# Two-layer graph network on layer-normalised node features with a residual output

A Trainium2 kernel in raw Bass, and a series of changes to it. Each change is traced through the code, then its result is given.

The kernel normalises `x` tile by tile, applies Relu and transposes the result into `HT` as a high and a low F32R part, so that each product of features and weights becomes three matmuls. The edge lists become the count matrix `AT`: 32-wide windows of edge rows are loaded, turned into one-hot tiles on the vector engine and multiplied on the tensor engine, with a fallback branch when the counts do not add up to `E`. Stage one forms `y1` in twenty half-width tiles, five before the counting and the rest interleaved with it, in the order that `stage1_order` gives to the tensor, scalar and sync streams. Layer one then sums `ws1` products, `AT` times `y1` and `b1`, and layer two does the same with `ws2` and `wn2` and adds `x` and `b2`. Each engine runs its own instruction stream, and named semaphores order every buffer, PSUM bank and DMA.

## The inputs

The reference program's inputs, by name, type and shape:

~~~text
x: float32 [1250, 1024]
src: int32 [41250]
dst: int32 [41250]
L0_gnn_Ws1: float32 [1024, 1024]
L0_gnn_Wn1: float32 [1024, 1024]
L0_gnn_b1: float32 [1024]
L0_gnn_Ws2: float32 [1024, 1024]
L0_gnn_Wn2: float32 [1024, 1024]
L0_gnn_b2: float32 [1024]
~~~

## The kernel

This version passes the check below.

~~~python
import concourse.bass as bass
from concourse import mybir
from contextlib import ExitStack
F32 = mybir.dt.float32
F32R = mybir.dt.float32r
F16 = mybir.dt.float16
I32 = mybir.dt.int32
ALU = mybir.AluOpType
ACT = mybir.ActivationFunctionType
P = 128
N = 1250
D = 1024
E = 41250
KF = D // P
NT = -(-N // P)
LAST = N - (NT - 1) * P
NPAD = NT * P
HALF = D // 2
HI, LO = 0, 1
PRODUCTS = ((HI, HI), (HI, LO), (LO, HI))
CH = ((0, 418), (418, 416), (834, 416))
WIN = 32
NW = NPAD // WIN
WPT = P // WIN
ROW = 10
EROWS = E // ROW
CAP = P * ROW
SAMPLE = 3
EP = 125
EPP = E // EP
RPP = EPP // ROW
NSAMP = RPP // SAMPLE
SLOTS = 8
EPS = 1e-5
EXACT = 4096
EARLY = 5
def up(size):
    return -(-size // 32) * 32
def rows_of(t):
    return LAST if t == NT - 1 else P
def stage1_order():
    order = []
    for g in range(NT // 2):
        tiles = [i for i in range(EARLY + 3 * g, EARLY + 3 * g + 3) if i < 2 * NT - 1]
        units = [("y1", i, k) for i in tiles for k in range(KF)]
        for n in (2 * g, 2 * g + 1):
            mine = units[len(units) * (n % 2) // 2:len(units) * (n % 2 + 1) // 2]
            for c in range(6):
                order += mine[len(mine) * c // 6:len(mine) * (c + 1) // 6]
                if c < 5:
                    order += [("count", n, 2 * c), ("count", n, 2 * c + 1)]
            if n < NT - 1:
                order.append(("turn", n))
    last = [("y1", 2 * NT - 1, k) for k in (5, 6, 7, 0, 1, 2, 3, 4)]
    return order + last[:3] + [("turn", NT - 1)] + last[3:6] + [("check",)] + last[6:]
def stage1_order_of(*kinds):
    events = stage1_order()
    for p, event in enumerate(events):
        ends = event[0] != "y1" or ("y1", event[1]) not in [e[:2] for e in events[p + 1:]]
        if event[0] in kinds and ends and event[:1] + event[2:] not in [("count", s) for s in range(ROW - 1)]:
            yield event
def gnn_kernel(nc, x, src, dst, ws1, wn1, b1, ws2, wn2, b2, out):
    edge_rows = nc.dram_tensor("edge_rows", (EROWS + P + 3, 2 * ROW), F32, kind="Internal").ap()
    y1_dram = nc.dram_tensor("y1_dram", (N, D), F32, kind="Internal").ap()
    ctx = ExitStack()
    with ctx:
        base = up(nc.sbuf_base)
        def at(name, shape, dt, offset):
            return nc.alloc_sbuf_tensor_at(name, shape, dt, offset=base + offset)
        def sem(name):
            return ctx.enter_context(nc.semaphore(name))
        AT0 = 2 * KF * N * 4
        R0 = AT0 + NT * NPAD * 4
        W0 = R0 + 2 * HALF * 4 * NT
        HT = at("HT", [P, 2, KF, N], F32R, 0)
        AT = at("AT", [P, NT, NPAD], F32R, AT0)
        xin = at("xin", [P, NT, D], F32, AT0)
        hbuf = at("hbuf", [P, 2, D], F32, AT0 + NT * D * 4)
        W = at("W", [P, KF, 2, HALF], F32R, W0)
        W_raw = at("W_raw", [P, KF, 2, HALF], F32, W0)
        o = R0
        onehot_src = at("onehot_src", [P, SLOTS, N], F16, o); o += up(SLOTS * N * 2)
        iota_f16 = at("iota_f16", [P, N], F16, o); o += up(N * 2)
        DST0 = o
        onehot_dst = at("onehot_dst", [P, WPT * ROW, WIN], F16, o); o += up(WPT * ROW * WIN * 2)
        window_edges = at("window_edges", [P, NW, 2 * ROW], F32, o); o += up(NW * 2 * ROW * 4)
        A_rows = at("A_rows", [P, N], F32, o); o += up(N * 4)
        A_cols = at("A_cols", [P, NT, P], F32, o); o += up(NT * P * 4)
        ident = at("ident", [P, P], F32, o); o += up(P * 4)
        assert o <= W0, o - W0
        o = W0 + KF * 2 * HALF * 4
        y1_out = at("y1_out", [P, 2, HALF], F32, o); o += up(2 * HALF * 4)
        edges = at("edges", [EP, RPP, 2, ROW], F32, o); o += up(EPP * 2 * 4)
        C0 = o
        edge_ints = at("edge_ints", [EP, 2, EPP], I32, R0)
        pad_row = at("pad_row", [P, 2 * ROW], F32, R0 + up(2 * EPP * 4))
        h1T = at("h1T", [P, KF, N], F32, R0)
        ST0 = W0 + 5 * 2 * HALF * 4
        W_st = at("W_st", [P, 2, KF, P], F32R, ST0)
        W_st_raw = at("W_st_raw", [P, 2, KF, P], F32, ST0)
        y_st = at("y_st", [P, 2, NT, P], F32R, ST0 + 2 * D * 4)
        y_st_raw = at("y_st_raw", [P, 2, NT, P], F32, ST0 + 2 * D * 4)
        y2 = at("y2", [P, NT, 2, HALF], F32R, R0)
        x_out = at("x_out", [P, 2, HALF], F32, W0 + KF * 2 * HALF * 4)
        b2_sb = at("b2_sb", [P, HALF], F32, W0 + KF * 2 * HALF * 4 + 2 * HALF * 4)
        o = max(C0, ST0 + 2 * D * 4 + 2 * NPAD * 4)
        b1_sb = at("b1_sb", [P, KF], F32, o); o += up(KF * 4)
        stats = at("stats", [P, 2, 2, 6], F32, o); o += up(2 * 2 * 6 * 4)
        mv = at("mv", [P, 2, 2], F32, o); o += 32
        iota32 = at("iota32", [P, WIN], F32, o); o += up(WIN * 4)
        degree = at("degree", [P, NT], F32, o); o += 64
        check = at("check", [P, 2], F32, o); o += 32
        ones = at("ones", [P, 1], F32, o); o += 32
        norm = at("norm", [P, 2, 2], F32, o); o += 32
        unused = at("unused", [P, 8], F32, o); o += 32
        minus_half = at("minus_half", [P, 1], F32, o); o += 32
        flags_f = at("flags_f", [P, 4], F32, o); o += 32
        flags = at("flags", [1, 2], I32, o); o += 32
        early = AT0 + (NT + 2) * D * 4
        samples = at("samples", [EP, NW], F32, early)
        row_f = at("row_f", [1, NW], F32, early + NW * 4)
        row_i = at("row_i", [1, NW], I32, early + 2 * NW * 4)
        win_start = at("win_start", [P, NW], F32, early + 3 * NW * 4)
        any_dst = at("any_dst", [P, 2, P], F16, DST0)
        zeros = at("zeros", [P, P], F16, DST0 + 2 * P * 2)
        assert base + o <= nc.sbuf_usable_end, (base + o, nc.sbuf_usable_end)
        PS = ctx.enter_context(nc.psum_tensor("PS", [P, 8, 512], F32))
        PSF = PS[:, :, :].rearrange("p b n -> p (b n)")
        x_in = sem("x_in"); edges_in = sem("edges_in"); consts_in = sem("consts_in"); b2_in = sem("b2_in")
        x_in_t = [sem(f"x_in_{t}") for t in range(NT)]
        setup = sem("setup"); pool_self = sem("pool_self"); dve_self = sem("dve_self"); act_self = sem("act_self")
        edges_cast = sem("edges_cast"); rows_saved = sem("rows_saved"); sampled = sem("sampled")
        counted = sem("counted"); row_found = sem("row_found"); windows_in = [sem(f"windows_in_{a}") for a in range(NT)]; rebased = sem("rebased")
        var_ready = sem("var_ready"); norm_self = sem("norm_self"); norm_ready = sem("norm_ready"); h_ready = sem("h_ready"); h_turned = sem("h_turned"); ht_hi = sem("ht_hi"); ht_lo = sem("ht_lo")
        w_raw = [sem(f"w_raw_{k}") for k in range(KF)]
        w_hi = sem("w_hi"); w_lo = sem("w_lo"); w_used = sem("w_used")
        dst_ready = sem("dst_ready")
        src_ready = sem("src_ready"); src_free = sem("src_free")
        counts_saved = sem("counts_saved")
        turned = sem("turned"); cols_ready = sem("cols_ready"); at_written = sem("at_written")
        y1_done = sem("y1_done"); y1_freed = sem("y1_freed"); y1_saved = [sem(f"y1_saved_{i}") for i in range(2)]
        check_ready = sem("check_ready"); check_summed = sem("check_summed"); flags_ready = sem("flags_ready")
        g_ready = sem("g_ready"); g_free = sem("g_free"); g_counts = sem("g_counts"); g_saved = sem("g_saved")
        g_turned = sem("g_turned"); g_cols = sem("g_cols"); g_written = sem("g_written"); g_self = sem("g_self")
        wst_in = sem("wst_in"); wst_hi = sem("wst_hi"); wst_lo = sem("wst_lo"); wst_used = sem("wst_used")
        yst_in = sem("yst_in"); yst_hi = sem("yst_hi"); yst_lo = sem("yst_lo")
        h1_done = sem("h1_done"); h1_freed = sem("h1_freed"); h1_hi = sem("h1_hi"); h1_lo = sem("h1_lo")
        tile_done = sem("tile_done"); y2_hi = sem("y2_hi"); tile_freed = sem("tile_freed")
        x2_in = [sem(f"x2_in_{i}") for i in range(2)]; x2_biased = sem("x2_biased")
        out_saved = [sem(f"out_saved_{i}") for i in range(2)]
        RING34 = (6, 7, 0, 1)
        BR1, Y1_BANKS = 4, 4
        ACH = ((0, 512), (512, 512), (1024, N - 1024))
        CHBANK = ((0, 1, 2), (3, 4, 5))
        block = ctx.enter_context(nc.Block())
        @block.sync
        def _(sp):
            sp.dma_start(edge_ints[:, 0, :], src.rearrange("(p e) -> p e", p=EP)).then_inc(edges_in, 16)
            sp.dma_start(edge_ints[:, 1, :], dst.rearrange("(p e) -> p e", p=EP)).then_inc(edges_in, 16)
            def load_x_tile(t):
                r = rows_of(t)
                sp.dma_start(xin[:r, t, :], x[t * P:t * P + r, :]).then_inc(x_in_t[t], 16)
            for t in range(3):
                load_x_tile(t)
            sp.wait_ge(setup, 1)
            sp.dma_start(edge_rows[EROWS:EROWS + P, :], pad_row[:, :]).then_inc(rows_saved, 16)
            sp.wait_ge(edges_cast, 2)
            sp.dma_start(edge_rows[0:EROWS, :].rearrange("(p r) c -> p (r c)", p=EP),
                         edges[:, :, :, :].rearrange("p r a c -> p (r a c)")).then_inc(rows_saved, 16)
            def slab_used(use, k):
                if k == KF - 1 and use == 0:
                    sp.wait_ge(y1_done, NT)
                elif k == KF - 1 and use % 2 == 0:
                    sp.wait_ge(tile_done, use // 2 * 2 * NT - NT)
                else:
                    sp.wait_ge(w_used, sum((KF - 1, KF - 1, KF - 1, KF, KF - 1, KF)[:use]) + k + 1)
            def load_w(m, half, k):
                sp.dma_start(W_raw[:, k, LO, :],
                             m[k * P:(k + 1) * P, half * HALF:(half + 1) * HALF]).then_inc(w_raw[k], 16)
            for t in range(3, NT):
                if 2 * (t - 3) < KF:
                    load_w(wn1, 0, 2 * (t - 3))
                    load_w(wn1, 0, 2 * (t - 3) + 1)
                load_x_tile(t)
            with nc.allow_non_contiguous_dma("4 KB bias as a column for each feature tile"):
                sp.dma_start(b1_sb[:, :], b1.rearrange("(k p) -> p k", p=P)).then_inc(consts_in, 16)
            sp.wait_ge(rows_saved, 32)
            sp.wait_ge(row_found, 1)
            for a in range(NT):
                with sp.Fori(a * WPT, (a + 1) * WPT) as w:
                    r = sp.value_load(row_i[0:1, bass.ds(w, 1)], min_val=0, max_val=EROWS)
                    sp.dma_start(window_edges[:, bass.ds(w, 1), :],
                                 edge_rows[bass.ds(r, P), :].unsqueeze(1)).then_inc(windows_in[a], 16)
            def save_y1(i):
                (half, t), r = divmod(i, NT), rows_of(i % NT)
                sp.wait_ge(y1_freed, Y1_BANKS + i + 1)
                sp.dma_start(y1_dram[t * P:t * P + r, half * HALF:(half + 1) * HALF],
                             y1_out[:r, i % 2, :]).then_inc(y1_saved[i % 2], 16)
            for i in range(EARLY):
                save_y1(i)
            for what, n, *step in stage1_order_of("y1", "turn"):
                if what == "turn":
                    sp.wait_ge(cols_ready, 2 * (n + 1) + 1)
                    sp.dma_start(AT[:, 0:NT - 1, n * P:(n + 1) * P].bitcast(F32), A_cols[:, 0:NT - 1, :]).then_inc(at_written, 16)
                    sp.dma_start(AT[:LAST, NT - 1, n * P:(n + 1) * P].bitcast(F32), A_cols[:LAST, NT - 1, :]).then_inc(at_written, 16)
                else:
                    if n == NT - 1:
                        for k in range(KF):
                            slab_used(0, k)
                            load_w(wn1, 1, k)
                    save_y1(n)
            sp.wait_ge(flags_ready, 1)
            redo = sp.value_load(flags[0:1, 0:1], min_val=0, max_val=1)
            with sp.If(redo != 0):
                sp.wait_ge(at_written, NT * 32)
                for t in range(NT):
                    sp.wait_ge(g_cols, 2 * t + 3)
                    sp.dma_start(AT[:, 0:NT - 1, t * P:(t + 1) * P].bitcast(F32), A_cols[:, 0:NT - 1, :]).then_inc(g_written, 16)
                    sp.dma_start(AT[:LAST, NT - 1, t * P:(t + 1) * P].bitcast(F32), A_cols[:LAST, NT - 1, :]).then_inc(g_written, 16)
                    sp.wait_ge(g_written, 32 * t + 32)
            sp.wait_ge(w_used, KF - 1 + 3)
            for j in range(KF):
                if j:
                    sp.wait_ge(wst_used, j)
                sp.dma_start(W_st_raw[:, LO, :, :],
                             ws1[:, j * P:(j + 1) * P].rearrange("(k p) c -> p k c", p=P)).then_inc(wst_in, 16)
                sp.wait_ge(y1_saved[0], NT * 16)
                sp.wait_ge(y1_saved[1], NT * 16)
                if j:
                    sp.wait_ge(h1_done, j)
                sp.dma_start(y_st_raw[:, LO, 0:NT - 1, :],
                             y1_dram[0:(NT - 1) * P, j * P:(j + 1) * P].rearrange("(s p) c -> p s c", p=P)).then_inc(yst_in, 16)
                sp.dma_start(y_st_raw[:LAST, LO, NT - 1, :],
                             y1_dram[(NT - 1) * P:N, j * P:(j + 1) * P]).then_inc(yst_in, 16)
            sp.wait_ge(h1_done, KF - 1)
            for k in range(KF):
                if k == 5:
                    sp.wait_ge(wst_used, KF)
                if k == 7:
                    sp.wait_ge(h1_done, KF)
                load_w(wn2, 0, k)
            def load_x(t, half, r, n):
                if n >= 2:
                    sp.wait_ge(out_saved[n % 2], 16 * (n // 2))
                sp.dma_start(x_out[:r, n % 2, :],
                             x[t * P:t * P + r, half * HALF:(half + 1) * HALF]).then_inc(x2_in[n % 2], 16)
            for half in range(2):
                if half:
                    sp.wait_ge(x2_biased, NT)
                else:
                    sp.wait_ge(h1_done, KF)
                sp.dma_start(b2_sb[:, :], b2[half * HALF:(half + 1) * HALF].partition_broadcast(P)).then_inc(b2_in, 16)
                for k in range(KF):
                    slab_used(2 + 2 * half, k)
                    load_w(ws2, half, k)
                for t in range(NT):
                    n = half * NT + t
                    load_x(t, half, rows_of(t), n)
                    if t == NT - 1 and half == 0:
                        for k in range(KF):
                            slab_used(3, k)
                            load_w(wn2, 1, k)
                    if t:
                        r = rows_of(t - 1)
                        sp.wait_ge(tile_freed, 4 + 2 * NT * half + NT + t)
                        sp.dma_start(out[(t - 1) * P:(t - 1) * P + r, half * HALF:(half + 1) * HALF],
                                     x_out[:r, (n - 1) % 2, :]).then_inc(out_saved[(n - 1) % 2], 16)
                sp.wait_ge(tile_freed, 4 + 2 * NT * (half + 1))
                sp.dma_start(out[(NT - 1) * P:N, half * HALF:(half + 1) * HALF],
                             x_out[:LAST, (NT - 1) % 2, :]).then_inc(out_saved[(NT - 1) % 2], 16)
            for i in range(2):
                sp.wait_ge(out_saved[i], NT * 16)
        @block.gpsimd
        def _(pool):
            nc.gpsimd.memset(pad_row[:, :], -1.0).then_inc(setup, 1)
            nc.gpsimd.iota(win_start[:, :], pattern=[[WIN, NW]], base=0, channel_multiplier=0,
                           allow_small_or_imprecise_dtypes=True).then_inc(setup, 1)
            nc.gpsimd.memset(unused[:, 0:1], 0.0).then_inc(cols_ready, 1)
            nc.gpsimd.memset(unused[:, 1:2], 0.0).then_inc(g_cols, 1)
            nc.gpsimd.memset(unused[:, 2:3], 0.0).then_inc(y1_freed, Y1_BANKS)
            nc.gpsimd.memset(unused[:, 3:4], 0.0).then_inc(h1_freed, 3 + 1)
            nc.gpsimd.memset(unused[:, 4:5], 0.0).then_inc(tile_freed, 4)
            nc.gpsimd.memset(ident[:, :], 0.0).then_inc(pool_self, 1)
            pool.wait_ge(pool_self, 1)
            nc.gpsimd.affine_select(out=ident[:, :], in_=ident[:, :], compare_op=ALU.not_equal, fill=1.0,
                                    base=0, pattern=[[-1, P]], channel_multiplier=1).then_inc(setup, 1)
            nc.gpsimd.memset(ones[:, :], 1.0).then_inc(setup, 1)
            nc.gpsimd.memset(minus_half[:, :], -0.5).then_inc(pool_self, 1)
            pool.wait_ge(pool_self, 2)
            nc.gpsimd.iota(iota32[:, :], pattern=[[1, WIN]], base=0, channel_multiplier=0,
                           allow_small_or_imprecise_dtypes=True).then_inc(pool_self, 1)
            nc.gpsimd.iota(iota_f16[:, :], pattern=[[1, N]], base=0, channel_multiplier=0,
                           allow_small_or_imprecise_dtypes=True).then_inc(src_free, SLOTS)
            def w_low(n, k):
                pool.wait_ge(w_hi, n + 1)
                nc.gpsimd.tensor_tensor(W[:, k, LO, :], W_raw[:, k, LO, :], W[:, k, HI, :].bitcast(F32),
                                        ALU.subtract).then_inc(w_lo, 1)
            for t in range(NT):
                r, m = rows_of(t), mv[:rows_of(t), t % 2, :]
                pool.wait_ge(var_ready, t + 1)
                nc.gpsimd.tensor_scalar(m[:, 1:2], m[:, 1:2], EPS, None, ALU.add)
                nc.gpsimd.tensor_scalar(m[:, 0:1], m[:, 0:1], -1.0, None, ALU.mult).then_inc(norm_self, 1)
                pool.wait_ge(norm_self, 2 * t + 1)
                if t >= 2:
                    pool.wait_ge(h_ready, t - 1)
                nc.gpsimd.tensor_tensor(norm[:r, t % 2, 1:2], m[:, 1:2], minus_half[:r, :], ALU.pow).then_inc(norm_self, 1)
                pool.wait_ge(norm_self, 2 * t + 2)
                nc.gpsimd.tensor_tensor(norm[:r, t % 2, 0:1], m[:, 0:1], norm[:r, t % 2, 1:2], ALU.mult).then_inc(norm_ready, 1)
                if 2 * t < KF:
                    w_low(2 * t, 2 * t)
                    w_low(2 * t + 1, 2 * t + 1)
            for a in range(NT):
                pool.wait_ge(windows_in[a], WPT * 16)
                tile_edges = window_edges[:, a * WPT:(a + 1) * WPT, ROW:]
                nc.gpsimd.tensor_tensor(tile_edges, tile_edges,
                                        win_start[:, a * WPT:(a + 1) * WPT].unsqueeze(2).to_broadcast([P, WPT, ROW]),
                                        ALU.subtract).then_inc(rebased, 1)
            for k in range(KF):
                w_low(KF + k, k)
            for k in range(KF):
                w_low(2 * KF + k, k)
            n = 3 * KF
            for half in range(2):
                for k in range(KF):
                    w_low(n, k)
                    n += 1
                pool.wait_ge(b2_in, 16 * (half + 1))
                for t in range(NT):
                    i, r = half * NT + t, rows_of(t)
                    pool.wait_ge(x2_in[i % 2], 16 * (i // 2 + 1))
                    nc.gpsimd.tensor_tensor(x_out[:r, i % 2, :], x_out[:r, i % 2, :], b2_sb[:r, :],
                                            ALU.add).then_inc(x2_biased, 1)
                if half == 0:
                    for k in range(KF):
                        w_low(n, k)
                        n += 1
        @block.scalar
        def _(act):
            def w_high(n, k):
                act.wait_ge(w_raw[k], 16 * (n // KF + 1))
                nc.scalar.activation(W[:, k, HI, :], W_raw[:, k, LO, :], ACT.Copy).then_inc(w_hi, 1)
            def save_y1(i):
                r = rows_of(i % NT)
                act.wait_ge(y1_done, i + 1)
                if i >= 2:
                    act.wait_ge(y1_saved[i % 2], 16 * (i // 2))
                nc.scalar.activation(y1_out[:r, i % 2, :], PS[:r, BR1 + i % Y1_BANKS, :], ACT.Copy).then_inc(y1_freed, 1)
            def transposed_high(t):
                r, b = rows_of(t), 2 * (t % 2)
                act.wait_ge(h_turned, t + 1)
                nc.scalar.activation(HT[:, HI, :, t * P:t * P + r],
                                     PSF[:, b * 512:b * 512 + D].rearrange("p (k c) -> p k c", k=KF)[:, :, 0:r],
                                     ACT.Copy).then_inc(ht_hi, 1)
            for t in range(NT):
                r = rows_of(t)
                act.wait_ge(x_in_t[t], 16)
                act.wait_ge(norm_ready, t + 1)
                if t >= 2:
                    act.wait_ge(h_turned, t - 1)
                nc.scalar.activation(hbuf[:r, t % 2, :], xin[:r, t, :], ACT.Relu, bias=norm[:r, t % 2, 0:1],
                                     scale=norm[:r, t % 2, 1:2]).then_inc(h_ready, 1)
                if 2 * t < KF:
                    w_high(2 * t, 2 * t)
                    w_high(2 * t + 1, 2 * t + 1)
                if t:
                    transposed_high(t - 1)
                if t in (6, 8):
                    save_y1((t - 6) // 2)
            transposed_high(NT - 1)
            for i in range(2, EARLY):
                save_y1(i)
            for what, n, *step in stage1_order_of("y1", "count", "turn"):
                if what == "count":
                    act.wait_ge(src_free, SLOTS + (n + 1) * WPT * ROW)
                    if n:
                        act.wait_ge(turned, n)
                    nc.scalar.activation(A_rows[:, :], PSF[:, 0:N], ACT.Copy,
                                         accum_out=degree[:, n:n + 1]).then_inc(counts_saved, 1)
                elif what == "turn":
                    act.wait_ge(turned, n + 1)
                    if n:
                        act.wait_ge(at_written, 32 * n)
                    nc.scalar.activation(A_cols[:, 0:NT - 1, :],
                                         PSF[:, 0:(NT - 1) * P].rearrange("p (s c) -> p s c", s=NT - 1), ACT.Copy).then_inc(cols_ready, 1)
                    nc.scalar.activation(A_cols[:LAST, NT - 1, :], PSF[:LAST, (NT - 1) * P:NT * P], ACT.Copy).then_inc(cols_ready, 1)
                else:
                    if n == NT - 1:
                        for k in range(KF):
                            w_high(KF + k, k)
                    save_y1(n)
            act.wait_ge(flags_ready, 1)
            redo = act.value_load(flags[0:1, 0:1], min_val=0, max_val=1)
            with act.If(redo != 0):
                act.wait_ge(at_written, 32 * NT)
                for t in range(NT):
                    act.wait_ge(g_counts, t + 1)
                    nc.scalar.activation(A_rows[:, :], PSF[:, 0:N], ACT.Copy).then_inc(g_saved, 1)
                    act.wait_ge(g_turned, t + 1)
                    if t:
                        act.wait_ge(g_written, 32 * t)
                    nc.scalar.activation(A_cols[:, 0:NT - 1, :],
                                         PSF[:, 0:(NT - 1) * P].rearrange("p (s c) -> p s c", s=NT - 1), ACT.Copy).then_inc(g_cols, 1)
                    nc.scalar.activation(A_cols[:LAST, NT - 1, :], PSF[:LAST, (NT - 1) * P:NT * P], ACT.Copy).then_inc(g_cols, 1)
                act.wait_ge(g_written, 32 * NT)
            def stationary_high(j):
                act.wait_ge(wst_in, 16 * j + 16)
                nc.scalar.activation(W_st[:, HI, :, :], W_st_raw[:, LO, :, :], ACT.Copy).then_inc(wst_hi, 1)
                act.wait_ge(yst_in, 32 * j + 32)
                nc.scalar.activation(y_st[:, HI, 0:NT - 1, :], y_st_raw[:, LO, 0:NT - 1, :], ACT.Copy).then_inc(yst_hi, 1)
                nc.scalar.activation(y_st[:LAST, HI, NT - 1, :], y_st_raw[:LAST, LO, NT - 1, :], ACT.Copy).then_inc(yst_hi, 1)
            def h1_save(j, parity):
                act.wait_ge(h1_done, j + 1)
                for c, (o_, w_) in enumerate(CH):
                    nc.scalar.activation(h1T[:, bass.ds(j, 1), o_:o_ + w_], PS[:, CHBANK[parity][c], 0:w_].unsqueeze(1),
                                         ACT.Identity, bias=b1_sb[:, bass.ds(j, 1)]).then_inc(h1_freed, 1)
            act.wait_ge(consts_in, 16)
            stationary_high(0)
            act.wait_ge(at_written, 32 * NT)
            with act.Fori(0, KF // 2 - 1) as q:
                for parity in range(2):
                    stationary_high(2 * q + parity + 1)
                    h1_save(2 * q + parity, parity)
            stationary_high(KF - 1)
            h1_save(KF - 2, 0)
            act.wait_ge(wst_used, KF)
            act.wait_ge(h1_freed, 1 + 3 * KF)
            for k in range(KF - 1):
                nc.scalar.activation(HT[:, HI, k, :], h1T[:, k, :], ACT.Copy).then_inc(h1_hi, 1)
            for k in range(5):
                w_high(2 * KF + k, k)
            act.wait_ge(h1_done, KF)
            for c, (o_, w_) in enumerate(CH):
                nc.scalar.activation(HT[:, HI, KF - 1, o_:o_ + w_], PS[:, CHBANK[1][c], 0:w_],
                                     ACT.Identity, bias=b1_sb[:, KF - 1:KF]).then_inc(h1_hi, 1)
            for k in range(5, KF):
                w_high(2 * KF + k, k)
            n = 3 * KF
            for half in range(2):
                for t in range(NT):
                    if t == NT - 1:
                        for k in range(KF):
                            w_high(n, k)
                            n += 1
                    r, i = rows_of(t), 2 * NT * half + t
                    act.wait_ge(tile_done, i + 1)
                    nc.scalar.activation(y2[:r, t, HI, :], PS[:r, RING34[i % 4], :], ACT.Copy).then_inc(y2_hi, 1)
                if half == 0:
                    for k in range(KF):
                        w_high(n, k)
                        n += 1
        @block.vector
        def _(dve):
            count = [0]
            def chain(ins):
                ins.then_inc(dve_self, 1)
                count[0] += 1
                dve.wait_ge(dve_self, count[0])
            dve.wait_ge(edges_in, 32)
            for a in range(2):
                nc.vector.tensor_copy(edges[:, :, a, :], edge_ints[:, a, :].rearrange("p (r c) -> p r c", c=ROW)).then_inc(edges_cast, 1)
            dve.wait_ge(edges_cast, 2)
            dve.wait_ge(setup, 2)
            for q in range(NSAMP):
                s = edges[:, SAMPLE * q, 1, 0:1]
                if q == 0:
                    chain(nc.vector.tensor_scalar(samples[:, :], win_start[:EP, :], s, None, ALU.is_gt))
                else:
                    ins = nc.vector.scalar_tensor_tensor(samples[:, :], win_start[:EP, :], s, samples[:, :], ALU.is_gt, ALU.add)
                    if q < NSAMP - 1:
                        chain(ins)
                    else:
                        ins.then_inc(sampled, 1)
            def statistics(t):
                r = rows_of(t)
                dve.wait_ge(x_in_t[t], 16)
                if t >= 2:
                    dve.wait_ge(norm_ready, t - 1)
                nc.vector.bn_stats(stats[:r, t % 2, 0, :], xin[:r, t, 0:HALF])
                chain(nc.vector.bn_stats(stats[:r, t % 2, 1, :], xin[:r, t, HALF:D]))
                nc.vector.bn_aggr(mv[:r, t % 2, :], stats[:r, t % 2, :, :].rearrange("p a b -> p (a b)")).then_inc(var_ready, 1)
            def low_of_h(t):
                r, b = rows_of(t), 2 * (t % 2)
                dve.wait_ge(ht_hi, t + 1)
                nc.vector.tensor_tensor(
                    HT[:, LO, :, t * P:t * P + r],
                    PSF[:, b * 512:b * 512 + D].rearrange("p (k c) -> p k c", k=KF)[:, :, 0:r],
                    HT[:, HI, :, t * P:t * P + r].bitcast(F32), ALU.subtract).then_inc(ht_lo, 1)
            for t in range(NT):
                statistics(t)
                if t >= 2:
                    low_of_h(t - 2)
                if t == 1:
                    dve.wait_ge(counted, 1)
                    chain(nc.vector.tensor_scalar(row_f[:, :], PS[0:1, 7, 0:NW], float(SAMPLE), float(-SAMPLE), ALU.mult, ALU.add))
                    chain(nc.vector.tensor_scalar(row_f[:, :], row_f[:, :], 0.0, None, ALU.max))
                    nc.vector.tensor_copy(row_i[:, :], row_f[:, :]).then_inc(row_found, 1)
            low_of_h(NT - 2)
            low_of_h(NT - 1)
            dve.wait_ge(pool_self, 3)
            with dve.Fori(0, NT) as a:
                dve.wait_ge(rebased, a + 1)
                dve.wait_ge(src_free, a * (WPT * ROW) + SLOTS)
                nc.vector.tensor_tensor(
                    onehot_dst[:, :, :].rearrange("p (w i) m -> p w i m", w=WPT),
                    window_edges[:, bass.ds(a * WPT, WPT), ROW:].unsqueeze(3).to_broadcast([P, WPT, ROW, WIN]),
                    iota32[:, :].unsqueeze(1).unsqueeze(1).to_broadcast([P, WPT, ROW, WIN]),
                    ALU.is_equal).then_inc(dst_ready, 1)
                for i in range(ROW):
                    for j in range(WPT):
                        q = i * WPT + j
                        dve.wait_ge(src_free, a * (WPT * ROW) + q + 1)
                        nc.vector.tensor_scalar(onehot_src[:, q % SLOTS, :], iota_f16[:, :],
                                                window_edges[:, bass.ds(a * WPT + j, 1), i], None,
                                                ALU.is_equal).then_inc(src_ready, 1)
            dve.wait_ge(counts_saved, NT)
            nc.vector.reduce_sum(check[:, 0:1], degree[:, :], axis=mybir.AxisListType.X)
            chain(nc.vector.reduce_max(check[:, 1:2], degree[:, :], axis=mybir.AxisListType.X))
            nc.vector.tensor_scalar(check[:, 1:2], check[:, 1:2], float(EXACT), None, ALU.is_gt).then_inc(check_ready, 1)
            dve.wait_ge(check_summed, 1)
            nc.vector.tensor_scalar(flags_f[0:1, 0:1], PS[0:1, BR1, 0:1], float(E), None, ALU.not_equal)
            chain(nc.vector.tensor_scalar(flags_f[0:1, 1:2], PS[0:1, BR1, 1:2], 0.0, None, ALU.is_gt))
            chain(nc.vector.tensor_tensor(flags_f[0:1, 1:2], flags_f[0:1, 0:1], flags_f[0:1, 1:2], ALU.max))
            nc.vector.tensor_copy(flags[0:1, :], flags_f[0:1, 0:2]).then_inc(flags_ready, 1)
            dve.wait_ge(flags_ready, 1)
            redo = dve.value_load(flags[0:1, 0:1], min_val=0, max_val=1)
            with dve.If(redo != 0):
                nc.vector.memset(zeros[:, :], 0.0).then_inc(g_free, 2)
                with dve.Fori(0, NT) as t:
                    with dve.Fori(0, RPP) as r:
                        for q in range(ROW):
                            dve.wait_ge(g_free, t * EPP + r * ROW + (q + 1))
                            nc.vector.tensor_scalar(onehot_src[:EP, q % 2, :], iota_f16[:EP, :],
                                                    edges[:, bass.ds(r, 1), 0, q], None, ALU.is_equal)
                            nc.vector.tensor_scalar(any_dst[:EP, q % 2, :], iota_f16[:EP, 0:P],
                                                    edges[:, bass.ds(r, 1), 1, q], None, ALU.is_equal).then_inc(g_ready, 1)
                    dve.wait_ge(g_ready, t * EPP + EPP)
                    nc.vector.tensor_scalar(edges[:, :, 1, :], edges[:, :, 1, :], float(P), None, ALU.subtract).then_inc(g_self, 1)
                    dve.wait_ge(g_self, t + 1)
            with dve.Fori(0, KF) as j:
                dve.wait_ge(wst_hi, j + 1)
                nc.vector.tensor_tensor(W_st[:, LO, :, :], W_st_raw[:, LO, :, :], W_st[:, HI, :, :].bitcast(F32),
                                        ALU.subtract).then_inc(wst_lo, 1)
                dve.wait_ge(yst_hi, 2 * j + 2)
                nc.vector.tensor_tensor(y_st[:, LO, 0:NT - 1, :], y_st_raw[:, LO, 0:NT - 1, :],
                                        y_st[:, HI, 0:NT - 1, :].bitcast(F32), ALU.subtract).then_inc(yst_lo, 1)
                nc.vector.tensor_tensor(y_st[:LAST, LO, NT - 1, :], y_st_raw[:LAST, LO, NT - 1, :],
                                        y_st[:LAST, HI, NT - 1, :].bitcast(F32), ALU.subtract).then_inc(yst_lo, 1)
            for k in range(KF - 1):
                dve.wait_ge(h1_hi, k + 1)
                nc.vector.tensor_tensor(HT[:, LO, k, :], h1T[:, k, :], HT[:, HI, k, :].bitcast(F32),
                                        ALU.subtract).then_inc(h1_lo, 1)
            for c, (o_, w_) in enumerate(CH):
                dve.wait_ge(h1_hi, KF + c)
                nc.vector.scalar_tensor_tensor(HT[:, LO, KF - 1, o_:o_ + w_], PS[:, CHBANK[1][c], 0:w_],
                                               b1_sb[:, KF - 1:KF], HT[:, HI, KF - 1, o_:o_ + w_].bitcast(F32),
                                               ALU.add, ALU.subtract).then_inc(h1_lo, 1)
            for half in range(2):
                for t in range(NT):
                    r, n = rows_of(t), 2 * NT * half + t
                    dve.wait_ge(y2_hi, NT * half + t + 1)
                    nc.vector.tensor_tensor(y2[:r, t, LO, :], PS[:r, RING34[n % 4], :], y2[:r, t, HI, :].bitcast(F32),
                                            ALU.subtract).then_inc(tile_freed, 1)
                for t in range(NT):
                    r, n = rows_of(t), 2 * NT * half + NT + t
                    dve.wait_ge(x2_biased, NT * half + t + 1)
                    dve.wait_ge(tile_done, n + 1)
                    i = (NT * half + t) % 2
                    nc.vector.tensor_tensor(x_out[:r, i, :], PS[:r, RING34[n % 4], :], x_out[:r, i, :],
                                            ALU.add).then_inc(tile_freed, 1)
        @block.tensor
        def _(pe):
            def turn_counts(saved, saved_n, done):
                pe.wait_ge(saved, saved_n)
                for s in range(NT):
                    r = rows_of(s)
                    last = nc.tensor.transpose(PSF[:r, s * P:(s + 1) * P], A_rows[:, s * P:s * P + r], ident[:, :])
                last.then_inc(done, 1)
            pe.wait_ge(setup, 4)
            pe.wait_ge(sampled, 1)
            nc.tensor.matmul(PS[0:1, 7, 0:NW], ones[:EP, :], samples[:, :], start=True, stop=True).then_inc(counted, 1)
            def slab_products(bank, t, k, first, last):
                r = rows_of(t)
                for m, (a, b) in enumerate(PRODUCTS):
                    ins = nc.tensor.matmul(PS[:r, bank, :], HT[:, a, k, t * P:t * P + r], W[:, k, b, :],
                                           start=first and m == 0, stop=last and m == 2)
                return ins
            def y1_products(i, k, first, last):
                (half, t), bank = divmod(i, NT), BR1 + i % Y1_BANKS
                if first:
                    pe.wait_ge(y1_freed, i + 1)
                    pe.wait_ge(ht_lo, t + 1)
                    if i == Y1_BANKS - 1:
                        pe.wait_ge(row_found, 1)
                if t == 0:
                    pe.wait_ge(w_lo, half * KF + k + 1)
                ins = slab_products(bank, t, k, first, last)
                if last:
                    ins.then_inc(y1_done, 1)
                elif t == NT - 1:
                    ins.then_inc(w_used, 1)
            units = [(i, k) for i in range(EARLY) for k in range(KF)]
            for t in range(NT):
                r = rows_of(t)
                pe.wait_ge(h_ready, t + 1)
                if t >= 2:
                    pe.wait_ge(ht_lo, t - 1)
                for k in range(KF):
                    c = 2 * (t % 2) * 512 + k * P
                    last = nc.tensor.transpose(PSF[:, c:c + r], hbuf[:r, t % 2, k * P:(k + 1) * P], ident[:r, :r])
                last.then_inc(h_turned, 1)
                for i, k in units[max(0, t - 3) * 4:max(0, t - 2) * 4]:
                    y1_products(i, k, k == 0, k == KF - 1)
            for i, k in units[(NT - 3) * 4:]:
                y1_products(i, k, k == 0, k == KF - 1)
            pe.wait_ge(ht_lo, NT)
            for what, *rest in stage1_order():
                n, step = (rest + [None])[0], rest[1:]
                if what == "y1":
                    i, k = n, step[0]
                    if i == 2 * NT - 1:
                        y1_products(i, k, k == 5, k == 4)
                    else:
                        y1_products(i, k, k == 0, k == KF - 1)
                elif what == "turn":
                    turn_counts(counts_saved, n + 1, turned)
                elif what == "count":
                    if step[0] == 0:
                        pe.wait_ge(dst_ready, n + 1)
                        pe.wait_ge(cols_ready, n * 2 + 1)
                    i = step[0]
                    pe.wait_ge(src_ready, n * (WPT * ROW) + (i + 1) * WPT)
                    for c, (o_, w_) in enumerate(ACH):
                        for j in range(WPT):
                            ins = nc.tensor.matmul(PS[j * WIN:(j + 1) * WIN, c, 0:w_],
                                                   onehot_dst[:, j * ROW + i, :],
                                                   onehot_src[:, (i * WPT + j) % SLOTS, o_:o_ + w_],
                                                   start=i == 0, stop=i == ROW - 1)
                    ins.then_inc(src_free, WPT)
                else:
                    pe.wait_ge(y1_freed, Y1_BANKS + 17)
                    pe.wait_ge(check_ready, 1)
                    nc.tensor.matmul(PS[0:1, BR1, 0:2], ones[:, :], check[:, :], start=True, stop=True).then_inc(check_summed, 1)
            pe.wait_ge(flags_ready, 1)
            redo = pe.value_load(flags[0:1, 0:1], min_val=0, max_val=1)
            wide = pe.value_load(flags[0:1, 1:2], min_val=0, max_val=1)
            with pe.If(redo != 0):
                with pe.Fori(0, NT) as t:
                    pe.wait_ge(g_cols, t * 2 + 1)
                    pe.wait_ge(cols_ready, 2 * NT + 1)
                    pe.wait_ge(g_ready, t * EPP + 1)
                    for c, (o_, w_) in enumerate(ACH):
                        nc.tensor.matmul(PS[:, c, 0:w_], zeros[:EP, :], iota_f16[:EP, 0:w_], start=True, stop=False)
                    with pe.Fori(0, RPP) as r:
                        for q in range(ROW):
                            pe.wait_ge(g_ready, t * EPP + r * ROW + (q + 1))
                            for c, (o_, w_) in enumerate(ACH):
                                ins = nc.tensor.matmul(PS[:, c, 0:w_], any_dst[:EP, q % 2, :],
                                                       onehot_src[:EP, q % 2, o_:o_ + w_], start=False, stop=False)
                            ins.then_inc(g_free, 1)
                    for c, (o_, w_) in enumerate(ACH):
                        ins = nc.tensor.matmul(PS[:, c, 0:w_], zeros[:EP, :], iota_f16[:EP, 0:w_], start=False, stop=True)
                    ins.then_inc(g_counts, 1)
                    turn_counts(g_saved, t + 1, g_turned)
                pe.wait_ge(g_cols, 2 * NT + 1)
                pe.wait_ge(g_written, 32 * NT)
            pe.wait_ge(y1_freed, Y1_BANKS + 2 * NT)
            pe.wait_ge(cols_ready, 2 * NT + 1)
            def feature_tile(j, parity, dt):
                banks = CHBANK[parity]
                pe.wait_ge(h1_freed, j * 3 + 1)
                pe.wait_ge(wst_lo, j + 1)
                for k in range(KF):
                    for m, (a, b) in enumerate(PRODUCTS):
                        for c, (o_, w_) in enumerate(CH):
                            ins = nc.tensor.matmul(PS[:, banks[c], 0:w_], W_st[:, a, k, :], HT[:, b, k, o_:o_ + w_],
                                                   start=k == 0 and m == 0, stop=False)
                ins.then_inc(wst_used, 1)
                pe.wait_ge(yst_lo, j * 2 + 2)
                pe.wait_ge(at_written, 32 * NT)
                for s in range(NT):
                    r = rows_of(s)
                    for part in (HI, LO):
                        for c, (o_, w_) in enumerate(CH):
                            ins = nc.tensor.matmul(PS[:, banks[c], 0:w_], y_st[:r, part, s, :].bitcast(dt),
                                                   AT[:r, s, o_:o_ + w_].bitcast(dt),
                                                   start=False, stop=s == NT - 1 and part == LO)
                ins.then_inc(h1_done, 1)
            def layer_two(half, dt):
                for t in range(NT):
                    pe.wait_ge(tile_freed, half * (2 * NT) + (t + 1))
                    if t in (0, 3, 6):
                        pe.wait_ge(h1_lo, KF + t // 3)
                    for k in range(KF):
                        if t == 0:
                            pe.wait_ge(w_lo, half * (2 * KF) + (2 * KF + k + 1))
                        ins = slab_products(RING34[t % 4], t, k, k == 0, k == KF - 1)
                        if k == KF - 1:
                            ins.then_inc(tile_done, 1)
                        elif t == NT - 1:
                            ins.then_inc(w_used, 1)
                for t in range(NT):
                    bank = RING34[(NT + t) % 4]
                    pe.wait_ge(tile_freed, half * (2 * NT) + (NT + t + 1))
                    for k in range(KF):
                        if t == 0:
                            pe.wait_ge(w_lo, half * (2 * KF) + (3 * KF + k + 1))
                        ins = slab_products(bank, t, k, k == 0, False)
                        if t == NT - 1:
                            ins.then_inc(w_used, 1)
                    if t == 0:
                        pe.wait_ge(tile_freed, half * (2 * NT) + (4 + NT))
                    for s in range(NT):
                        r = rows_of(s)
                        for part in (HI, LO):
                            ins = nc.tensor.matmul(PS[:rows_of(t), bank, :], AT[:r, s, t * P:t * P + rows_of(t)].bitcast(dt),
                                                   y2[:r, s, part, :].bitcast(dt),
                                                   start=False, stop=s == NT - 1 and part == LO)
                    ins.then_inc(tile_done, 1)
            for want, dt in ((0, F32R), (1, F32)):
                with pe.If(wide == want):
                    with pe.Fori(0, KF // 2) as q:
                        for parity in range(2):
                            feature_tile(q * 2 + parity, parity, dt)
                    with pe.Fori(0, 2) as half:
                        layer_two(half, dt)
def kernel(x, src, dst, L0_gnn_Ws1, L0_gnn_Wn1, L0_gnn_b1, L0_gnn_Ws2, L0_gnn_Wn2, L0_gnn_b2):
    import numpy as np
    import concourse.bacc as bacc
    from concourse.bass_utils import run_bass_kernel_spmd
    nc = bacc.Bacc("TRN2", target_bir_lowering=False, num_devices=1)
    arrays, args = {}, []
    for name, a in (("x", x), ("src", src), ("dst", dst), ("ws1", L0_gnn_Ws1), ("wn1", L0_gnn_Wn1), ("b1", L0_gnn_b1),
                    ("ws2", L0_gnn_Ws2), ("wn2", L0_gnn_Wn2), ("b2", L0_gnn_b2)):
        a = np.ascontiguousarray(a)
        arrays[name + "_in"] = a
        args.append(nc.dram_tensor(name + "_in", a.shape, mybir.dt.from_np(a.dtype), kind="ExternalInput").ap())
    args.append(nc.dram_tensor("out_0", (N, D), F32, kind="ExternalOutput").ap())
    gnn_kernel(nc, *args)
    r = run_bass_kernel_spmd(nc, [arrays], core_ids=[0])
    return r.results[0]["out_0"]
~~~

## The check

Each version is built for the chip and then run in the instruction-level simulator with its race detector on. The run must end, and the outputs must be finite and agree with the reference within bounds. A version can fail by a data race (a PSUM bank conflict among them), a semaphore race, a deadlock, NaN or inf, wrong values, a read of memory that it has not written, or a refusal by the build. The simulator fills memory that was never written with NaN and refuses most reads of bytes that still belong to an earlier tile.

## Change 1, to the kernel above

~~~diff
--- before.py
+++ after.py
@@ -178,10 +178,9 @@
                 sp.dma_start(W_raw[:, k, LO, :],
                              m[k * P:(k + 1) * P, half * HALF:(half + 1) * HALF]).then_inc(w_raw[k], 16)
             for t in range(3, NT):
-                if 2 * (t - 3) < KF:
-                    load_w(wn1, 0, 2 * (t - 3))
-                    load_w(wn1, 0, 2 * (t - 3) + 1)
                 load_x_tile(t)
+                load_w(wn1, 0, t - 3)
+            load_w(wn1, 0, KF - 1)
             with nc.allow_non_contiguous_dma("4 KB bias as a column for each feature tile"):
                 sp.dma_start(b1_sb[:, :], b1.rearrange("(k p) -> p k", p=P)).then_inc(consts_in, 16)
             sp.wait_ge(rows_saved, 32)
@@ -306,9 +305,8 @@
                 nc.gpsimd.tensor_tensor(norm[:r, t % 2, 1:2], m[:, 1:2], minus_half[:r, :], ALU.pow).then_inc(norm_self, 1)
                 pool.wait_ge(norm_self, 2 * t + 2)
                 nc.gpsimd.tensor_tensor(norm[:r, t % 2, 0:1], m[:, 0:1], norm[:r, t % 2, 1:2], ALU.mult).then_inc(norm_ready, 1)
-                if 2 * t < KF:
-                    w_low(2 * t, 2 * t)
-                    w_low(2 * t + 1, 2 * t + 1)
+                if t < KF:
+                    w_low(t, t)
             for a in range(NT):
                 pool.wait_ge(windows_in[a], WPT * 16)
                 tile_edges = window_edges[:, a * WPT:(a + 1) * WPT, ROW:]
@@ -359,15 +357,14 @@
                     act.wait_ge(h_turned, t - 1)
                 nc.scalar.activation(hbuf[:r, t % 2, :], xin[:r, t, :], ACT.Relu, bias=norm[:r, t % 2, 0:1],
                                      scale=norm[:r, t % 2, 1:2]).then_inc(h_ready, 1)
-                if 2 * t < KF:
-                    w_high(2 * t, 2 * t)
-                    w_high(2 * t + 1, 2 * t + 1)
+                if t < KF:
+                    w_high(t, t)
                 if t:
                     transposed_high(t - 1)
-                if t in (6, 8):
-                    save_y1((t - 6) // 2)
+                if t in (5, 7, 9):
+                    save_y1((t - 5) // 2)
             transposed_high(NT - 1)
-            for i in range(2, EARLY):
+            for i in range(3, EARLY):
                 save_y1(i)
             for what, n, *step in stage1_order_of("y1", "count", "turn"):
                 if what == "count":
@@ -608,9 +605,9 @@
                     c = 2 * (t % 2) * 512 + k * P
                     last = nc.tensor.transpose(PSF[:, c:c + r], hbuf[:r, t % 2, k * P:(k + 1) * P], ident[:r, :r])
                 last.then_inc(h_turned, 1)
-                for i, k in units[max(0, t - 3) * 4:max(0, t - 2) * 4]:
+                for i, k in units[max(0, t - 2) * 4:max(0, t - 1) * 4]:
                     y1_products(i, k, k == 0, k == KF - 1)
-            for i, k in units[(NT - 3) * 4:]:
+            for i, k in units[(NT - 2) * 4:]:
                 y1_products(i, k, k == 0, k == KF - 1)
             pe.wait_ge(ht_lo, NT)
             for what, *rest in stage1_order():
~~~

The change handles first-half `wn1` slabs one per tile in the load, `w_high` and `w_low`, starts the early `y1_products` one tile sooner, and moves the early `save_y1` calls. Two things are to be checked: whether each `y1_saved` wait precedes reuse of its `y1_out` slot, and whether each `w_lo` count that `y1_products` awaits can be reached without a later `h_turned` or `y1_done`.

The scalar engine calls `save_y1` for i = 0, 1, 2 at tiles 5, 7 and 9, then for 3 and 4. Slot `i % 2` of `y1_out` is first rewritten at i = 2, and `act.wait_ge(y1_saved[i % 2], 16 * (i // 2))` stands before that write, on a semaphore that only this slot's DMAs raise. Reuse of the slots is guarded.

Each scalar tile t below 8 now gives one `w_hi`, and `w_low(t, t)` one `w_lo`. Tensor tile 3 takes `units[4:8]`, whose k = 4 to 7 await `w_lo` 5 to 8 with `h_turned` at 4. Scalar tile 5 passes its `h_turned` wait of 4, runs `w_high(5, 5)` for `w_hi` 6, and enters `transposed_high(4)`, which awaits `h_turned` 5. Pool therefore stops at `w_lo` 6.

Unit (0, 6) needs 7, from `w_high(6, 6)` in scalar tile 6. The scalar engine needs the fifth `h_turned`, which the tensor engine gives only after unit (0, 6). Both wait forever. `save_y1(0)` in tile 5 would hold `w_high(6, 6)` back too, but `transposed_high(4)` precedes it.

Verdict: it deadlocks.

Result: the version deadlocked.

~~~text
DeadlockException: Deadlock detected!
simulate(): machine quiescent with 23 timeline(s) still parked — deadlock:
  core 0 I-1071: parked on SemWait { wait: SyncWait { sync_type: semaphore, id: 138, ant_name: Some("h_turned"), wait_mode: sem_ge_imm, wait_value: Some(5), wait_reg: None }, receive_overhead_ns: 8 }
  core 0 I-1073: parked on DeviceAcquire { device: Engine { engine: Activation, component: WAIT_STAGE }, role: OTHER, parts: DeviceParts { mask: 65535, mode: 0 } }
  core 0 I-1076: parked on DeviceAcquire { device: Engine { engine: Activation, component: WAIT_STAGE }, role: OTHER, parts: DeviceParts { mask: 65535, mode: 0 } }
  core 0 I-1626: parked on SemWait { wait: SyncWait { sync_type: semaphore, id: 139, ant_name: Some("ht_hi"), wait_mode: sem_ge_imm, wait_value: Some(5), wait_reg: None }, receive_overhead_ns: 7 }
[cut]
~~~

## Change 2, to the kernel above

~~~diff
--- before.py
+++ after.py
@@ -359,15 +359,14 @@
                     act.wait_ge(h_turned, t - 1)
                 nc.scalar.activation(hbuf[:r, t % 2, :], xin[:r, t, :], ACT.Relu, bias=norm[:r, t % 2, 0:1],
                                      scale=norm[:r, t % 2, 1:2]).then_inc(h_ready, 1)
-                if 2 * t < KF:
-                    w_high(2 * t, 2 * t)
-                    w_high(2 * t + 1, 2 * t + 1)
+                if t < KF:
+                    w_high(t, t)
                 if t:
                     transposed_high(t - 1)
-                if t in (6, 8):
-                    save_y1((t - 6) // 2)
+                if t in (5, 7, 9):
+                    save_y1((t - 5) // 2)
             transposed_high(NT - 1)
-            for i in range(2, EARLY):
+            for i in range(3, EARLY):
                 save_y1(i)
             for what, n, *step in stage1_order_of("y1", "count", "turn"):
                 if what == "count":
~~~

The change makes the scalar engine run one `w_high` per tile over eight tiles instead of two per tile over four, and moves its early `save_y1` calls to tiles 5, 7 and 9. Two things are to be checked: whether each early `save_y1` finds its `y1_done` count reachable, and whether the `w_hi` counts that Pool's paired `w_low` calls await can arrive before Pool's next `norm_ready`.

`save_y1(0)` at scalar tile 5 awaits `y1_done` 1. The tensor engine gives that after unit (0, 7) in its tile 4, which awaits `w_lo` 8. Pool's `w_low(7, 7)` awaits `w_hi` 8, and `w_high(7, 7)` now stands in scalar tile 7. Tile 5 would wait for tile 7, so this call cannot find its count. It is a fault, but the streams stop before scalar tile 5.

In its first iteration Pool gives `norm_ready` 1 and then still runs `w_low(0, 0)` and `w_low(1, 1)`, which await `w_hi` 1 and 2. The scalar engine's tile 0 writes `hbuf` and runs only `w_high(0, 0)`, so `w_hi` is 1. Its tile 1 has, right after its `x_in_t` wait, `act.wait_ge(norm_ready, t + 1)`, a wait for 2, and `w_high(1, 1)` stands behind that wait.

Pool raises `norm_ready` to 2 in its second iteration, behind `w_low(1, 1)`. Pool thus holds at `w_hi` 1 of 2, and the scalar engine at `norm_ready` 1 of 2. Each owes the other the missing increment, and the circle closes at tile 1.

Verdict: it deadlocks.

Result: the version deadlocked.

~~~text
DeadlockException: Deadlock detected!
simulate(): machine quiescent with 34 timeline(s) still parked — deadlock:
  core 0 I-1035: parked on SemWait { wait: SyncWait { sync_type: semaphore, id: 136, ant_name: Some("norm_ready"), wait_mode: sem_ge_imm, wait_value: Some(2), wait_reg: None }, receive_overhead_ns: 8 }
  core 0 I-1037: parked on DeviceAcquire { device: Engine { engine: Activation, component: WAIT_STAGE }, role: OTHER, parts: DeviceParts { mask: 65535, mode: 0 } }
  core 0 I-1039: parked on DeviceAcquire { device: Engine { engine: Activation, component: WAIT_STAGE }, role: OTHER, parts: DeviceParts { mask: 65535, mode: 0 } }
  core 0 I-1042: parked on DeviceAcquire { device: Engine { engine: Activation, component: WAIT_STAGE }, role: OTHER, parts: DeviceParts { mask: 65535, mode: 0 } }
[cut]
~~~

## Change 3, to the kernel above

~~~diff
--- before.py
+++ after.py
@@ -129,13 +129,13 @@
         x_in = sem("x_in"); edges_in = sem("edges_in"); consts_in = sem("consts_in"); b2_in = sem("b2_in")
         x_in_t = [sem(f"x_in_{t}") for t in range(NT)]
         setup = sem("setup"); pool_self = sem("pool_self"); dve_self = sem("dve_self"); act_self = sem("act_self")
-        edges_cast = sem("edges_cast"); rows_saved = sem("rows_saved"); sampled = sem("sampled")
+        edges_cast = sem("edges_cast"); rows_saved = sem("rows_saved"); edges_back = sem("edges_back"); sampled = sem("sampled")
         counted = sem("counted"); row_found = sem("row_found"); windows_in = [sem(f"windows_in_{a}") for a in range(NT)]; rebased = sem("rebased")
         var_ready = sem("var_ready"); norm_self = sem("norm_self"); norm_ready = sem("norm_ready"); h_ready = sem("h_ready"); h_turned = sem("h_turned"); ht_hi = sem("ht_hi"); ht_lo = sem("ht_lo")
         w_raw = [sem(f"w_raw_{k}") for k in range(KF)]
         w_hi = sem("w_hi"); w_lo = sem("w_lo"); w_used = sem("w_used")
         dst_ready = sem("dst_ready")
-        src_ready = sem("src_ready"); src_free = sem("src_free")
+        src_ready = sem("src_ready"); act_src_ready = sem("act_src_ready"); src_free = sem("src_free")
         counts_saved = sem("counts_saved")
         turned = sem("turned"); cols_ready = sem("cols_ready"); at_written = sem("at_written")
         y1_done = sem("y1_done"); y1_freed = sem("y1_freed"); y1_saved = [sem(f"y1_saved_{i}") for i in range(2)]
@@ -155,18 +155,6 @@
         block = ctx.enter_context(nc.Block())
         @block.sync
         def _(sp):
-            sp.dma_start(edge_ints[:, 0, :], src.rearrange("(p e) -> p e", p=EP)).then_inc(edges_in, 16)
-            sp.dma_start(edge_ints[:, 1, :], dst.rearrange("(p e) -> p e", p=EP)).then_inc(edges_in, 16)
-            def load_x_tile(t):
-                r = rows_of(t)
-                sp.dma_start(xin[:r, t, :], x[t * P:t * P + r, :]).then_inc(x_in_t[t], 16)
-            for t in range(3):
-                load_x_tile(t)
-            sp.wait_ge(setup, 1)
-            sp.dma_start(edge_rows[EROWS:EROWS + P, :], pad_row[:, :]).then_inc(rows_saved, 16)
-            sp.wait_ge(edges_cast, 2)
-            sp.dma_start(edge_rows[0:EROWS, :].rearrange("(p r) c -> p (r c)", p=EP),
-                         edges[:, :, :, :].rearrange("p r a c -> p (r a c)")).then_inc(rows_saved, 16)
             def slab_used(use, k):
                 if k == KF - 1 and use == 0:
                     sp.wait_ge(y1_done, NT)
@@ -177,10 +165,25 @@
             def load_w(m, half, k):
                 sp.dma_start(W_raw[:, k, LO, :],
                              m[k * P:(k + 1) * P, half * HALF:(half + 1) * HALF]).then_inc(w_raw[k], 16)
-            for t in range(3, NT):
-                if 2 * (t - 3) < KF:
-                    load_w(wn1, 0, 2 * (t - 3))
-                    load_w(wn1, 0, 2 * (t - 3) + 1)
+            def load_x_tile(t):
+                r = rows_of(t)
+                sp.dma_start(xin[:r, t, :], x[t * P:t * P + r, :]).then_inc(x_in_t[t], 16)
+            load_x_tile(0)
+            sp.dma_start(edge_ints[:, 0, :], src.rearrange("(p e) -> p e", p=EP)).then_inc(edges_in, 16)
+            sp.dma_start(edge_ints[:, 1, :], dst.rearrange("(p e) -> p e", p=EP)).then_inc(edges_in, 16)
+            for t in range(1, 5):
+                load_x_tile(t)
+                if t < 4:
+                    load_w(wn1, 0, 2 * (t - 1))
+                    load_w(wn1, 0, 2 * (t - 1) + 1)
+            sp.wait_ge(setup, 1)
+            sp.dma_start(edge_rows[EROWS:EROWS + P, :], pad_row[:, :]).then_inc(rows_saved, 16)
+            sp.wait_ge(edges_cast, 2)
+            sp.dma_start(edge_rows[0:EROWS, :].rearrange("(p r) c -> p (r c)", p=EP),
+                         edges[:, :, :, :].rearrange("p r a c -> p (r a c)")).then_inc(rows_saved, 16)
+            load_w(wn1, 0, 6)
+            load_w(wn1, 0, 7)
+            for t in range(5, NT):
                 load_x_tile(t)
             with nc.allow_non_contiguous_dma("4 KB bias as a column for each feature tile"):
                 sp.dma_start(b1_sb[:, :], b1.rearrange("(k p) -> p k", p=P)).then_inc(consts_in, 16)
~~~

The change reorders the opening DMAs on the sync queue, putting x tile 0 before the edge lists and most `wn1` slabs before the `edge_rows` stores, and adds semaphores `edges_back` and `act_src_ready`. Two things are to be checked: whether each x tile and `W_raw` slab is still loaded exactly once on its own semaphore, and whether the `setup` and `edges_cast` waits can be met before the loads queued behind them.

`load_x_tile(0)` comes first, the loop `for t in range(1, 5)` loads x tiles 1 to 4, and `for t in range(5, NT)` loads 5 to 9: ten loads on ten `x_in_t` semaphores. Inside the first loop t = 1, 2, 3 load slabs 0 and 1, 2 and 3, 4 and 5, and the two explicit lines load 6 and 7: eight loads, each raising its own `w_raw[k]` to 16, the count `w_high` awaits for n below 8. The readers of `xin` and `w_high` wait on the semaphore of the tile or slab they read, and `w_low` waits for the `w_hi` that `w_high` gives, so the new issue order changes no pairing.

`sp.wait_ge(setup, 1)` is met by Pool's opening memset of `pad_row`, which has no wait before it. `sp.wait_ge(edges_cast, 2)` is met by two vector copies behind `dve.wait_ge(edges_in, 32)`, and both edge DMAs are issued before the wait. Neither Pool's memset nor these copies need slabs 6 and 7 or x tiles 5 to 9, so the sync stream goes on. Two DMAs of 16 make 32 only when both have landed, as the Trainium skill ("DMA: Bandwidth & Descriptors") says of the full increment.

Verdict: it passes the check.

Result: the version passed the check.
